# A change to a kernel

A Trainium2 kernel in Tile for eight cores. Each change is traced through the code before it is run; then its result is given, and at the end why.

## The inputs

From the reference program:

~~~python
kernel_name = 'mk_metaformer_d1_conv_nhwc256_r2_9c6d52'
~~~

The reference program's inputs, by name, type and shape, before any split over the cores:

~~~text
x: bfloat16 [1, 256, 64, 128]
L0_conv_protein_pair: bfloat16 [1, 256, 256, 64]
L0_conv_compound_pair: bfloat16 [1, 64, 64, 64]
L0_conv_z_mask: bfloat16 [1, 256, 64, 1]
L0_conv_ln_w: bfloat16 [128]
L0_conv_ln_b: bfloat16 [128]
L0_conv_lnc_w: bfloat16 [64]
L0_conv_lnc_b: bfloat16 [64]
L0_conv_gate_w: bfloat16 [128, 64]
L0_conv_gate_b: bfloat16 [64]
L0_conv_lin_w: bfloat16 [128, 64]
L0_conv_lin_b: bfloat16 [64]
L0_conv_eg_w: bfloat16 [128, 128]
L0_conv_eg_b: bfloat16 [128]
L0_conv_as_w: bfloat16 [64, 128]
L0_conv_as_b: bfloat16 [128]
L0_ffn_Wr: bfloat16 [128, 8]
L0_ffn_br: bfloat16 [8]
L0_ffn_ln_g: bfloat16 [8, 128]
L0_ffn_ln_b: bfloat16 [8, 128]
L0_ffn_W1: bfloat16 [8, 128, 512]
L0_ffn_b1: bfloat16 [8, 512]
L0_ffn_W2: bfloat16 [8, 512, 128]
L0_ffn_b2: bfloat16 [8, 128]
~~~

## The kernel

This version passes the check below. Parts that the changes do not touch are left out, as marked.

~~~python
import concourse.bass as bass
import concourse.tile as tile
from concourse import mybir
from concourse.masks import make_identity
BF = mybir.dt.bfloat16
F32 = mybir.dt.float32
AF = mybir.ActivationFunctionType
OP = mybir.AluOpType
AX = mybir.AxisListType
CORES = ("core_a", "core_b", "hbm")
GROUPS = [list(range(8))]
I32 = mybir.dt.int32
C0 = 0.25
# ... lines 14 to 21 left out
def bc(ap, shape):
    return ap.to_broadcast(shape)
def kernel(tc, ins, outs):
    nc = tc.nc
    V, S, G, T, Y = nc.vector, nc.scalar, nc.gpsimd, nc.tensor, nc.sync
# ... lines 27 to 29 left out
    ins = {k: v[tuple(slice(None) for _ in v.shape)] for k, v in ins.items()}
# ... lines 31 to 37 left out
    ):
        xs = cst.tile([128, 2, 8, 128], BF, name="xs")
# ... lines 40 to 46 left out
        wr = cst.tile([128, 8], BF, name="wr")
        br = cst.tile([1, 8], BF, name="br")
        cp = cst.tile([64, 64, 8], BF, name="cp")
        vrow = cst.tile([18, 128], BF, name="vrow")
        asw = cst.tile([64, 128], BF, name="asw")
        asb = cst.tile([1, 128], BF, name="asb")
        b1 = cst.tile([1, 8, 512], BF, name="b1")
        b2d = cst.tile([128, 4, 128], BF, name="b2d")
        ident = cst.tile([128, 128], BF, name="ident")
        make_identity(nc, ident[:])
        G.dma_start(out=bcat[:, 0:64], in_=ins[p + "gate_b"].unsqueeze(0))
        G.dma_start(out=bcat[:, 64:192], in_=ins[p + "eg_b"].unsqueeze(0))
        G.dma_start(out=bcat[:, 192:256], in_=ins[p + "lin_b"].unsqueeze(0))
        G.dma_start(out=msk[:], in_=ins[p + "z_mask"][0].rearrange("(h p) j o -> p h (j o)", p=128))
        for h in range(2):
            Y.dma_start(out=xs[:, h], in_=x[h])
        S.dma_start(out=vz[0:1, :], in_=ins[p + "ln_w"].unsqueeze(0))
        S.dma_start(out=vz[1:2, :], in_=ins[p + "ln_b"].unsqueeze(0))
        S.dma_start(out=wcat[:, 0:64], in_=ins[p + "gate_w"])
        S.dma_start(out=wcat[:, 64:192], in_=ins[p + "eg_w"])
        S.dma_start(out=wcat[:, 192:256], in_=ins[p + "lin_w"])
        S.dma_start(out=wr[:], in_=ins[f + "Wr"])
# ... lines 69 to 75 left out
        for k in range(2):
            Y.dma_start(out=vrow[16:17, 64 * k:64 * k + 64], in_=ins[p + "lnc_w"].unsqueeze(0))
            Y.dma_start(out=vrow[17:18, 64 * k:64 * k + 64], in_=ins[p + "lnc_b"].unsqueeze(0))
        Y.dma_start(out=asw[:], in_=ins[p + "as_w"])
        Y.dma_start(out=asb[:], in_=ins[p + "as_b"].unsqueeze(0))
        Y.dma_start(out=br[:], in_=ins[f + "br"].unsqueeze(0))
        Y.dma_start(out=b1[:].rearrange("p e h -> p (e h)"), in_=ins[f + "b1"].rearrange("e h -> (e h)").unsqueeze(0))
        S.preload_act_table(AF.Gelu)
        orow = cst.tile([1, 2, 128], BF, name="orow")
        V.memset(orow[:, 0], 1.0 / (128 * C0))
        V.memset(orow[:, 1], 1.0)
        c0 = cst.tile([128, 1], F32, name="c0")
        V.memset(c0[:], C0)
        ones = cst.tile([128, 128], BF, name="ones")
        G.memset(ones[:], 1.0)
        mh = cst.tile([128, 16], F32, name="mh")
        G.tensor_scalar(out=mh[:], in0=msk[:].rearrange("p h j -> p (h j)"), scalar1=0.5, scalar2=0.0, op0=OP.mult, op1=OP.add)
        mhx = cst.tile([128, 16, 64], BF, name="mhx")
        G.tensor_copy(out=mhx[:], in_=bc(mh[:].unsqueeze(2), [128, 16, 64]))
        G.memset(b2d[:], 0.0)
        for t in range(4):
            o = 64 * (t % 2) + 8 * t
            Y.dma_start(out=b2d[o:o + 8, t, :], in_=ins[f + "b2"])
        tag = cst.tile([128, 8, 8], I32, name="tag")
        G.iota(tag[:], pattern=[[0, 8], [-1, 8]], base=7, channel_multiplier=0)
        it = cst.tile([128, 64], F32, name="it")
        G.iota(it[:], pattern=[[1, 64]], base=-256, channel_multiplier=0, allow_small_or_imprecise_dtypes=True)
        islot = cst.tile([128, 64, 8], BF, name="islot")
        G.tensor_copy(out=islot[:], in_=bc(it[:].unsqueeze(2), [128, 64, 8]))
        pslot = cst.tile([128, 1], F32, name="pslot")
        for k in range(2):
            G.iota(pslot[64 * k:64 * k + 64, :], pattern=[[0, 1]], base=-256, channel_multiplier=1, allow_small_or_imprecise_dtypes=True)
        tri = cst.tile([128, 128], BF, name="tri")
        G.memset(tri[:], 1.0)
        G.affine_select(out=tri[:], in_=tri[:], pattern=[[1, 128]], compare_op=OP.is_gt, fill=0.0, base=0, channel_multiplier=-1)
        cpT = cst.tile([128, 4, 2, 64], BF, name="cpT")
        G.memset(cpT[:], 0.0)
        asd = cst.tile([128, 2, 128], BF, name="asd")
        G.memset(asd[:], 0.0)
        def tp_tile():
            return ps.tile([128, 1024], BF, tag="tp", name="tp")
        def tpf_tile():
            return ps.tile([128, 512], F32, tag="tp", name="tpf")
        def mm_tile():
            return ps.tile([128, 1024], F32, tag="mm", name="mm")
        def y_tile(dt=F32):
            return ps.tile([128, 512 if dt == F32 else 1024], dt, tag="y", name="y")
        def ln_chain(s, n, nt, specs, rs, nm):
            w = nt * len(specs)
            me, mo, qe, qo = s[:, :, 1], s[:, :, 4], s[:, :, 2], s[:, :, 5]
            d = wk.tile([128, nt], F32, tag=f"d{nt}", name="d")
# ... lines 127 to 149 stand in the diff
            return mt
        st = cst.tile([128, 16, 6], F32, name="st")
        send1 = [cst.tile([128, 8, 8, 8], BF, name=f"send1_{h}") for h in range(2)]
        recv1 = [cst.tile([128, 8, 8, 8], BF, name=f"recv1_{h}") for h in range(2)]
        send2 = [cst.tile([128, 8, 8, 8], BF, name=f"send2_{h}") for h in range(2)]
        recv2 = [cst.tile([128, 8, 8, 8], BF, name=f"recv2_{h}") for h in range(2)]
        gm = cst.tile([128, 2, 8, 128], BF, name="gm")
        ppT = cst.tile([128, 8, 2, 256], BF, name="ppT")
        w1 = cst.tile([128, 8, 512], BF, name="w1")
        wz = cst.tile([128, 256], BF, name="wz")
        csb = cst.tile([128, 16], F32, name="csb")
        lgx = cst.tile([128, 2, 8, 8], F32, name="lgx")
        asbc = cst.tile([128, 128], BF, name="asbc")
        flat = lambda t: t[:].rearrange("p r a b -> p r (a b)")
        with (
            tc.collective(replica_groups=GROUPS, shared_outs=[t[:] for t in recv1 + recv2], sems=4) as cc,
            tc.manual_schedule(engines={mybir.EngineType.PE}),
        ):
            def send(k, dst, src):
                return cc.remote_dma_broadcast_einops(flat(dst), flat(src), remote_sem=cc.sems[k], rearrange="R p S f -> S p R f")
            vt = tp_tile()
            T.transpose(vt[:, 0:2], vz[:], ident[0:2, 0:2])
            vec = cst.tile([128, 2], F32, name="vecz")
            S.copy(out=vec[:], in_=vt[:, 0:2])
            sg = cst.tile([128, 2], F32, name="sgz")
            S.activation(out=sg[:, 0:1], in_=vec[:, 0:1], func=AF.Identity, scale=-1.0 / 128)
            S.activation(out=sg[:, 1:2], in_=vec[:, 1:2], func=AF.Identity, scale=1.0 / (128 * C0), bias=sg[:, 0:1])
            mz = cst.tile([128, 128], BF, name="mz")
            S.activation(out=mz[:], in_=ident[:], func=AF.Identity, scale=vec[:, 0:1], bias=sg[:, 1:2])
            rr, nms = [], []
            for h in range(2):
                for j in range(8):
# ... lines 182 to 188 stand in the diff
            for h in range(2):
                xt = y_tile(BF)
                for j in range(8):
                    T.transpose(xt[:, 128 * j:128 * j + 128], xs[:, h, j], ident[:])
                xr = wk.tile([128, 1024], BF, tag="xr", name="xr")
                S.copy(out=xr[:], in_=xt[:])
                xrs.append(xr)
            m = mm_tile()
            T.matmul(m[:, 0:256], mz[:], wcat[:], start=True, stop=False)
            T.matmul(m[:, 0:256], orow[:, 0], bcat[:], start=False, stop=True)
            S.copy(out=wz[:], in_=m[:, 0:256])
            def pair_T(c):
                pt = y_tile(BF)
                ptv = pt[:].rearrange("p (c k i) -> p c k i", c=2, k=2)
                for k in range(2):
                    for kh in range(2):
                        for ih in range(2):
                            T.transpose(ptv[:, k, kh, 128 * ih:128 * ih + 128], pp[:, ih, 128 * kh:128 * kh + 128, c + k], ident[:])
                S.copy(out=ppT[:, c], in_=ptv[:, 0])
# ... lines 208 to 210 left out
            def normalise(h):
                xh = wk.tile([128, 8, 128], BF, tag="xh", name="xh")
                for j in range(8):
                    (G if j in (2, 4, 7) else V).tensor_scalar(out=xh[:, j], in0=xs[:, h, j], scalar1=nms[h][:, j:j + 1], scalar2=rr[h][:, j:j + 1], op0=OP.add, op1=OP.mult)
                xt = tp_tile()
                xT = wk.tile([128, 1024], BF, tag="xT", name="xT")
                for j in range(8):
                    T.transpose(xt[:, 128 * j:128 * j + 128], xh[:, j], ident[:])
                S.activation(out=xT[:, 0:512], in_=xt[:, 0:512], func=AF.Identity, bias=c0[:], scale=1.0)
                V.tensor_scalar(out=xT[:, 512:1024], in0=xt[:, 512:1024], scalar1=C0, scalar2=None, op0=OP.add)
                xTs.append(xT)
            def gates_mm(h):
                ab = wk.tile([128, 8, 64], BF, tag="ab", name="ab")
                te = wk.tile([128, 8, 192], BF, tag="te", name="te")
                for q in range(2):
                    m = mm_tile()
                    mv = m[:].rearrange("p (t c) -> p t c", t=4)
                    for k in range(4):
                        j = 4 * q + k
                        T.matmul(mv[:, k], xTs[h][:, 128 * j:128 * j + 128], wz[:], start=True, stop=True)
                    js = slice(4 * q, 4 * q + 4)
                    S.activation(out=te[:, js], in_=mv[:, :, 0:192], func=AF.Tanh, scale=0.5)
                    V.scalar_tensor_tensor(out=ab[:, js], in0=te[:, js, 0:64], scalar=1.0, in1=mhx[:, 8 * h + 4 * q:8 * h + 4 * q + 4], op0=OP.add, op1=OP.mult)
                    V.tensor_tensor(out=send1[h][:, :, js, :].rearrange("p s j c -> p j s c"), in0=ab[:, js].rearrange("p j (s c) -> p j s c", s=8),
                                    in1=mv[:, :, 192:256].rearrange("p j (s c) -> p j s c", s=8), op=OP.mult)
                inc1.append(send(h, recv1[h], send1[h]))
                for j in range(8):
                    G.tensor_scalar(out=gm[:, h, j], in0=te[:, j, 64:192], scalar1=1.0, scalar2=mh[:, h * 8 + j:h * 8 + j + 1], op0=OP.add, op1=OP.mult)
# ... lines 239 to 245 left out
            ct = y_tile(BF)
            for c in range(8):
                q, k = divmod(c, 2)
                T.transpose(ct[64 * k:64 * k + 64, 64 * q:64 * q + 64], cp[:, :, c], ident[0:64, 0:64])
            for k in range(2):
                V.tensor_copy(out=cpT[64 * k:64 * k + 64, :, k, :], in_=ct[64 * k:64 * k + 64, 0:256].rearrange("p (q j) -> p q j", q=4))
            for c in range(2, 8, 2):
                pair_T(c)
            m = y_tile()
            for h in range(2):
                for j in range(8):
                    T.matmul(m[:, 64 * h + 8 * j:64 * h + 8 * j + 8], xrs[h][:, 128 * j:128 * j + 128], wr[:], start=True, stop=True)
            T.matmul(m[:, 128:136], ones[:], wr[:], start=True, stop=True)
# ... lines 259 to 264 stand in the diff
                for c in range(8):
                    q, k = divmod(c, 2)
                    T.transpose(at[64 * k:64 * k + 64, 128 * q:128 * q + 128],
                                recv1[ih][:, :, :, c].rearrange("p r j -> p (r j)"), ident[:])
                abT = wk.tile([128, 4, 128], BF, tag="abT", name="abT")
                S.copy(out=abT[:], in_=at[:, 0:512].rearrange("p (q i) -> p q i", q=4))
                bl = mm_tile()
                bv = bl[:, 0:512].rearrange("p (c j) -> p c j", c=8)
                for c in range(8):
                    for kh in range(2):
                        T.matmul(bv[:, c], ppT[:, c, kh, 128 * ih:128 * ih + 128],
                                 recv1[kh][:, :, :, c].rearrange("p r j -> p (r j)"), start=(c == 0 and kh == 0), stop=False, skip_group_check=True)
                for q in range(4):
                    T.matmul(bv[:, 2 * q:2 * q + 2], abT[:, q], cpT[:, q], start=False, stop=(q == 3), skip_group_check=True)
                src = bl[:, 0:512].rearrange("p (c r j) -> p r j c", c=8, r=8)
                V.tensor_copy(out=send2[ih][:, 0:4], in_=src[:, 0:4])
                S.copy(out=send2[ih][:, 4:8], in_=src[:, 4:8])
# ... lines 282 to 308 stand in the diff
        pw = cst.tile([128, 4, 64], BF, name="pw")
        cmax = cst.tile([128, 4], BF, name="cmax")
        fin = cst.tile([128, 16, 128], BF, name="fin")
# ... lines 312 to 425 stand in the diff
            m = mm_tile()
            for c in range(4):
                T.matmul(m[:, 256 * c:256 * c + 256], w1[:, e, 128 * c:128 * c + 128], xcs[g][:, e].rearrange("p k s -> p (k s)"), start=True, stop=True)
            ht = hb.tile([128, 4, 256], BF, tag="ht", name="ht")
            hts[g, e] = ht
            S.activation(out=ht[:], in_=m[:].rearrange("p (c t) -> p c t", c=4), func=AF.Gelu)
        def down(g, e, y):
            ht = hts.pop((g, e))
            for q in range(2):
                o = y[:, 256 * (e % 2) + 128 * q:256 * (e % 2) + 128 * q + 128]
# ... lines 436 to 457 stand in the diff
                (recv,) = cc.sems
                inc = cc.remote_dma_broadcast_einops(every[:], fv.rearrange("p j d -> p (j d)"), remote_sem=recv, repeat="R p f -> S p R f")
                cc.wait_inc(recv, inc, acquire=[every[:]])
            h, j0 = divmod(t0, 8)
            ov = out[0, 128 * h:128 * h + 128].rearrange("p (r j) d -> p r j d", r=8)
            Y.dma_start(out=ov[:, :, j0:j0 + nt, :], in_=every[:].rearrange("p r (j d) -> p r j d", j=nt))
        def fullest():
            call = wk.tile([128, 8, 2], BF, tag="call", name="call", bufs=1)
            cm = wk.tile([128, 2], BF, tag="cm", name="cm", bufs=1)
            V.tensor_reduce(out=cm[:], in_=bc(cmax[:, 0:3].unsqueeze(1), [128, 2, 3]), axis=AX.X, op=OP.max)
            with tc.collective(replica_groups=GROUPS, shared_outs=[call[:]], sems=1) as cc:
                (recv,) = cc.sems
                inc = cc.remote_dma_broadcast_einops(call[:], cm[:], remote_sem=recv, repeat="R p f -> S p R f")
                cc.wait_inc(recv, inc, acquire=[call[:]])
# ... lines 472 to 526 stand in the diff
                        y = y_tile()
                    up(g, e)
                    down(g, e, y)
                    if e % 2:
                        S.copy(out=ysb[g][:, e - 1:e + 1].rearrange("p e q d -> p (e q d)"), in_=y[:])
                combine(g, 0, 2, True)
~~~

## The check

Each version is built for the chip and then run in the instruction-level simulator with its race detector on. The run must end, and the outputs must be finite and agree with the reference within bounds. A version can fail by a data race, a semaphore race, a deadlock, NaN or inf, wrong values, a read of memory that it has not written, or a refusal by the build. The simulator fills memory that was never written with NaN and refuses most reads of bytes that still belong to an earlier tile. Tile gives a tile its slot at its first write; tiles of one tag take their slots in the order in which the code first writes them, while other ready work may be reordered; a deadlock over slots is found when the kernel is built. The race detector takes semaphore waits and drains, with what follows from them, as order. Queue order serves between TensorE's matmuls and transposes, except in the row-tile case below; on another engine it does not order a compute instruction's write after an earlier compute instruction's read, whatever the distance. It also counts as data races, when nothing orders them, two engines on one PSUM bank and 32-partition quadrant, reads included; two matmuls from different row tiles of one tiling mode into one bank and quadrant; and two Pool instructions in which different Q7 cores both read or both write the same 16 partitions, the cores being counted from each operand's start partition. A wait on an engine's compute instruction covers its earlier compute instructions. Most reads of SBUF or PSUM bytes last written under another tensor's name are refused, padding included.

## Change 1, to the kernel above

~~~diff
--- before.py
+++ after.py
@@ -127,23 +127,35 @@
             q = wk.tile([128, nt], F32, tag=f"q{nt}", name="q")
             v = wk.tile([128, w], F32, tag=f"v{w}", name="v")
             a = wk.tile([128, w], F32, tag=f"a{w}", name="a")
-            V.tensor_tensor(out=d[:], in0=me, in1=mo, op=OP.subtract)
-            V.tensor_tensor(out=q[:], in0=qe, in1=qo, op=OP.add)
+            L = []
+            TT = lambda o, i0, i1, op: L.append(lambda: V.tensor_tensor(out=o, in0=i0, in1=i1, op=op))
+            TS = lambda o, i0, s1, s2, op0, op1=OP.bypass: L.append(lambda: V.tensor_scalar(out=o, in0=i0, scalar1=s1, scalar2=s2, op0=op0, **({} if s2 is None else {"op1": op1})))
+            ST = lambda o, i0, sc, i1, op0, op1: L.append(lambda: V.scalar_tensor_tensor(out=o, in0=i0, scalar=sc, in1=i1, op0=op0, op1=op1))
+            TT(d[:], me, mo, OP.subtract)
+            TT(q[:], qe, qo, OP.add)
             for k, (mul, eps) in enumerate(specs):
                 sl = slice(nt * k, nt * k + nt)
-                V.scalar_tensor_tensor(out=v[:, sl], in0=d[:], scalar=0.25 * mul, in1=d[:], op0=OP.mult, op1=OP.mult)
-                V.tensor_scalar(out=a[:, sl], in0=q[:], scalar1=mul / n, scalar2=eps, op0=OP.mult, op1=OP.add)
-            V.tensor_tensor(out=v[:], in0=v[:], in1=a[:], op=OP.add)
-            V.tensor_scalar(out=rs.bitcast(I32), in0=v[:].bitcast(I32), scalar1=-0.5, scalar2=float(0x5F3759DF), op0=OP.mult, op1=OP.add)
+                ST(v[:, sl], d[:], 0.25 * mul, d[:], OP.mult, OP.mult)
+                TS(a[:, sl], q[:], mul / n, eps, OP.mult, OP.add)
             if nm is not None:
-                V.tensor_tensor(out=nm, in0=me, in1=mo, op=OP.add)
-                V.tensor_scalar(out=nm, in0=nm, scalar1=-0.5, scalar2=None, op0=OP.mult)
-            V.tensor_tensor(out=v[:], in0=v[:], in1=rs, op=OP.mult)
-            V.scalar_tensor_tensor(out=a[:], in0=v[:], scalar=0.5, in1=rs, op0=OP.mult, op1=OP.mult)
-            V.scalar_tensor_tensor(out=rs, in0=a[:], scalar=-1.5, in1=rs, op0=OP.add, op1=OP.mult)
-            V.scalar_tensor_tensor(out=v[:], in0=a[:], scalar=-1.5, in1=v[:], op0=OP.add, op1=OP.mult)
-            V.scalar_tensor_tensor(out=a[:], in0=v[:], scalar=0.5, in1=rs, op0=OP.mult, op1=OP.mult)
-            V.scalar_tensor_tensor(out=rs, in0=a[:], scalar=-1.5, in1=rs, op0=OP.add, op1=OP.mult)
+                TT(nm, me, mo, OP.add)
+            TT(v[:], v[:], a[:], OP.add)
+            if nm is not None:
+                TS(nm, nm, -0.5, None, OP.mult)
+            TS(rs.bitcast(I32), v[:].bitcast(I32), -0.5, float(0x5F3759DF), OP.mult, OP.add)
+            TT(v[:], v[:], rs, OP.mult)
+            ST(a[:], v[:], 0.5, rs, OP.mult, OP.mult)
+            ST(rs, a[:], -1.5, rs, OP.add, OP.mult)
+            ST(v[:], a[:], -1.5, v[:], OP.add, OP.mult)
+            ST(a[:], v[:], 0.5, rs, OP.mult, OP.mult)
+            ST(rs, a[:], -1.5, rs, OP.add, OP.mult)
+            return L
+        def run(*lists):
+            lists = [list(l) for l in lists]
+            while any(lists):
+                for l in lists:
+                    if l:
+                        l.pop(0)()
         def fold_mat(eng, g, s, nm):
             mt = cst.tile([128, 128], BF, name=nm)
             eng.tensor_scalar(out=mt[:], in0=ident[:], scalar1=g, scalar2=s, op0=OP.mult, op1=OP.add)
@@ -182,7 +194,7 @@
                     V.bn_stats(out=st[:, h * 8 + j], in_=xs[:, h, j])
                 nm = wk.tile([128, 8], F32, tag="nm8", name="nm")
                 r = wk.tile([128, 8], F32, tag="r8", name="r")
-                ln_chain(st[:, h * 8:h * 8 + 8], 128, 8, [(1.0 + 1e-5, 1e-11)], r[:], nm[:])
+                run(ln_chain(st[:, h * 8:h * 8 + 8], 128, 8, [(1.0 + 1e-5, 1e-11)], r[:], nm[:]))
                 rr.append(r)
                 nms.append(nm)
             xrs = []
@@ -259,6 +271,28 @@
             T.matmul(m[:, 136:144], orow[:, 1], br[:], start=True, stop=True)
             V.tensor_copy(out=lgx[:].rearrange("p h j e -> p (h j e)"), in_=m[:, 0:128])
             V.tensor_copy(out=csb[:], in_=m[:, 128:144])
+            vt = y_tile(BF)
+            T.transpose(vt[:, 0:18], vrow[:], ident[0:18, 0:18])
+            vec = cst.tile([128, 18], F32, name="vece")
+            V.tensor_copy(out=vec[:], in_=vt[:, 0:18])
+            sge = cst.tile([128, 8], F32, name="sge")
+            se = cst.tile([128, 8], F32, name="se")
+            V.tensor_scalar(out=sge[:], in0=vec[:, 0:8], scalar1=-1.0 / 128, scalar2=None, op0=OP.mult)
+            V.scalar_tensor_tensor(out=se[:], in0=vec[:, 8:16], scalar=1.0 / (128 * C0), in1=sge[:], op0=OP.mult, op1=OP.add)
+            mc = cst.tile([64, 128], BF, name="mc")
+            lb = cst.tile([64, 128], BF, name="lb")
+            for k in range(2):
+                V.tensor_scalar(out=mc[:, 64 * k:64 * k + 64], in0=ident[0:64, 0:64], scalar1=-1.0 / 64, scalar2=vec[0:64, 16:17], op0=OP.add, op1=OP.mult)
+            V.tensor_scalar(out=lb[:], in0=ones[0:64, :], scalar1=vec[0:64, 17:18], scalar2=None, op0=OP.mult)
+            m = y_tile()
+            T.matmul(m[:, 0:128], mc[:], asw[:], start=True, stop=True)
+            T.matmul(m[:, 128:256], lb[:], asw[:], start=True, stop=False)
+            T.matmul(m[:, 128:256], orow[:, 1], asb[:], start=False, stop=True)
+            for k in range(2):
+                sl = slice(64 * k, 64 * k + 64)
+                S.copy(out=asd[sl, k], in_=m[sl, 0:128])
+            S.copy(out=asbc[:], in_=m[:, 128:256])
+            mes = [fold_mat(G, vec[:, e:e + 1], se[:, e:e + 1], f"me{e}") for e in range(8)]
             inc2 = []
             for ih in range(2):
                 at = tp_tile()
@@ -282,27 +316,6 @@
                 inc2.append(send(2 + ih, recv2[ih], send2[ih]))
             for ih in range(2):
                 cc.wait_inc(cc.sems[2 + ih], inc2[ih], acquire=[recv2[ih][:]])
-            vt = y_tile(BF)
-            T.transpose(vt[:, 0:18], vrow[:], ident[0:18, 0:18])
-            vec = cst.tile([128, 18], F32, name="vece")
-            V.tensor_copy(out=vec[:], in_=vt[:, 0:18])
-            sge = cst.tile([128, 8], F32, name="sge")
-            se = cst.tile([128, 8], F32, name="se")
-            V.tensor_scalar(out=sge[:], in0=vec[:, 0:8], scalar1=-1.0 / 128, scalar2=None, op0=OP.mult)
-            V.scalar_tensor_tensor(out=se[:], in0=vec[:, 8:16], scalar=1.0 / (128 * C0), in1=sge[:], op0=OP.mult, op1=OP.add)
-            mc = cst.tile([64, 128], BF, name="mc")
-            lb = cst.tile([64, 128], BF, name="lb")
-            for k in range(2):
-                V.tensor_scalar(out=mc[:, 64 * k:64 * k + 64], in0=ident[0:64, 0:64], scalar1=-1.0 / 64, scalar2=vec[0:64, 16:17], op0=OP.add, op1=OP.mult)
-            V.tensor_scalar(out=lb[:], in0=ones[0:64, :], scalar1=vec[0:64, 17:18], scalar2=None, op0=OP.mult)
-            m = y_tile()
-            T.matmul(m[:, 0:128], mc[:], asw[:], start=True, stop=True)
-            T.matmul(m[:, 128:256], lb[:], asw[:], start=True, stop=False)
-            T.matmul(m[:, 128:256], orow[:, 1], asb[:], start=False, stop=True)
-            for k in range(2):
-                sl = slice(64 * k, 64 * k + 64)
-                S.copy(out=asd[sl, k], in_=m[sl, 0:128])
-            S.copy(out=asbc[:], in_=m[:, 128:256])
         tt = cst.tile([128, 16, 128], F32, name="tt")
         xf = cst.tile([128, 16, 128], BF, name="xf")
         sel = cst.tile([128, 16, 8], BF, name="sel")
@@ -312,114 +325,128 @@
         st2 = cst.tile([128, 16, 6], F32, name="st2")
         st3 = cst.tile([128, 16, 6], F32, name="st3")
         rows = [dr.tile([64, 128], BF, name=f"rows{g}") for g in range(4)]
-        xcs, pwts = {}, {}
-        def conv_out(t0, nt, ptile):
-            h, j0 = divmod(t0, 8)
-            ts = slice(t0, t0 + nt)
-            rv = recv2[h]
-            s2, s3 = st2[:, ts], st3[:, ts]
-            early = t0 < 8
-            bl = wk.tile([128, nt, 64], BF, tag=f"bl{nt}", name="bl")
-            for k in range(0, nt, 4):
-                (S.copy if early else G.tensor_copy)(out=bl[:, k:k + 4].rearrange("p j (d c) -> p j d c", d=8), in_=rv[:, :, j0 + k:j0 + k + 4, :].rearrange("p d j c -> p j d c"))
-            for k in range(nt):
-                V.bn_stats(out=s2[:, k], in_=rv[:, :, j0 + k, :])
-            r = wk.tile([128, nt], F32, tag=f"r{nt}", name="r")
-            ln_chain(s2, 64, nt, [(1.0, 1e-5)], r[:], None)
-            cu = wk.tile([128, nt, 128], BF, tag="cu4" if nt == 4 else "xh", name="cu")
-            cv = wk.tile([128, nt, 128], BF, tag="cv4" if nt == 4 else "xr", name="cv")
-            for k0 in range(0, nt, 4):
+        xcs, pwts, mys = {}, {}, {}
+        class unit:
+            def __init__(self, t0, nt):
+                self.t0, self.nt = t0, nt
+                self.h, self.j0 = divmod(t0, 8)
+                self.s2, self.s3 = st2[:, t0:t0 + nt], st3[:, t0:t0 + nt]
+                w = lambda sh, tag, dt=F32: wk.tile([128] + sh, dt, tag=f"{tag}{nt}", name=tag)
+                self.r, self.nm, self.r2, self.nr = w([nt], "r"), w([nt], "nm"), w([2 * nt], "r2"), w([nt], "nr")
+                self.bl = w([nt, 64], "bl", BF)
+                big = lambda t4, t8: wk.tile([128, nt, 128], BF, tag=t4 if nt == 4 else t8, name=t4)
+                self.cu, self.cv, self.cT = big("cu4", "xh"), big("cv4", "xr"), big("cT4", "xT")
+                self.lg, self.l2, self.mx, self.ms = w([nt, 8], "lg"), w([nt, 8], "l2"), w([nt, 8], "mx"), w([nt], "ms")
+                self.ti = w([nt, 8], "ti", I32)
+                self.m = {}
+            def bn(self):
+                return [lambda k=k: V.bn_stats(out=self.s2[:, k], in_=recv2[self.h][:, :, self.j0 + k, :]) for k in range(self.nt)]
+            def c1(self):
+                return ln_chain(self.s2, 64, self.nt, [(1.0, 1e-5)], self.r[:], None)
+            def blc(self, k0, eng):
+                (S.copy if eng is S else eng.tensor_copy)(out=self.bl[:, k0:k0 + 4].rearrange("p j (d c) -> p j d c", d=8),
+                                                          in_=recv2[self.h][:, :, self.j0 + k0:self.j0 + k0 + 4, :].rearrange("p d j c -> p j d c"))
+            def tr(self, k0):
                 bt = tp_tile()
                 for k in range(2):
-                    T.transpose(bt[:, 128 * k:128 * k + 128], bl[:, k0 + 2 * k:k0 + 2 * k + 2].rearrange("p a b -> p (a b)"), ident[:])
-                bT = wk.tile([128, 256], BF, tag="bT", name="bT")
-                S.copy(out=bT[:], in_=bt[:, 0:256])
-                m = ptile()
+                    T.transpose(bt[:, 128 * k:128 * k + 128], self.bl[:, k0 + 2 * k:k0 + 2 * k + 2].rearrange("p a b -> p (a b)"), ident[:])
+                self.bT = wk.tile([128, 256], BF, tag="bT", name="bT")
+                S.copy(out=self.bT[:], in_=bt[:, 0:256])
+            def um(self, k0, ptile):
+                m = self.m[k0] = ptile()
                 for k in range(2):
-                    um = T.matmul(m[:, 256 * k:256 * k + 256], bT[:, 128 * k:128 * k + 128], asd[:].rearrange("p a b -> p (a b)"), start=True, stop=True)
-                for k in range(4):
-                    V.scalar_tensor_tensor(out=cu[:, k0 + k], in0=m[:, 128 * k:128 * k + 128], scalar=r[:, k0 + k:k0 + k + 1], in1=asbc[:], op0=OP.mult, op1=OP.add)
-                V.tensor_tensor(out=cv[:, k0:k0 + 4], in0=cu[:, k0:k0 + 4], in1=gm[:, h, j0 + k0:j0 + k0 + 4], op=OP.mult)
-                for k in range(k0, k0 + 4, 2):
-                    (V if early and k == 0 else G).tensor_tensor(out=tt[:, t0 + k:t0 + k + 2], in0=cv[:, k:k + 2], in1=xs[:, h, j0 + k:j0 + k + 2], op=OP.add)
-                for k in range(k0, k0 + 4):
-                    V.bn_stats(out=s3[:, k], in_=tt[:, t0 + k])
-            nm = wk.tile([128, nt], F32, tag=f"nm{nt}", name="nm")
-            r2 = wk.tile([128, 2 * nt], F32, tag=f"r2{nt}", name="r2")
-            ln_chain(s3, 128, nt, [(1.0 + 1e-5, 1e-10), (1.0, 1e-5)], r2[:], nm[:])
-            for k in range(nt):
-                (V if k % 4 == 0 or early and k % 2 == 0 else G).tensor_scalar(out=xf[:, t0 + k], in0=tt[:, t0 + k], scalar1=nm[:, k:k + 1], scalar2=r2[:, k:k + 1], op0=OP.add, op1=OP.mult)
-            cT = wk.tile([128, nt, 128], BF, tag="cT4" if nt == 4 else "xT", name="cT")
-            for k0 in range(0, nt, 4):
+                    T.matmul(m[:, 256 * k:256 * k + 256], self.bT[:, 128 * k:128 * k + 128], asd[:].rearrange("p a b -> p (a b)"), start=True, stop=True)
+            def cus(self, k0):
+                m = self.m[k0]
+                return [lambda k=k: V.scalar_tensor_tensor(out=self.cu[:, k0 + k], in0=m[:, 128 * k:128 * k + 128], scalar=self.r[:, k0 + k:k0 + k + 1], in1=asbc[:], op0=OP.mult, op1=OP.add)
+                        for k in range(4)]
+            def cvs(self, k0, e0, e1):
+                j = self.j0 + k0
+                V.tensor_tensor(out=self.cv[:, k0:k0 + 4], in0=self.cu[:, k0:k0 + 4], in1=gm[:, self.h, j:j + 4], op=OP.mult)
+                for k, eng in ((2, e1), (0, e0)):
+                    eng.tensor_tensor(out=tt[:, self.t0 + k0 + k:self.t0 + k0 + k + 2], in0=self.cv[:, k0 + k:k0 + k + 2], in1=xs[:, self.h, j + k:j + k + 2], op=OP.add)
+            def s3s(self, k0):
+                return [lambda k=k: V.bn_stats(out=self.s3[:, k0 + k], in_=tt[:, self.t0 + k0 + k]) for k in range(4)]
+            def c2(self):
+                sh = [128, self.nt, 8]
+                L = ln_chain(self.s3, 128, self.nt, [(1.0 + 1e-5, 1e-10), (1.0, 1e-5)], self.r2[:], self.nm[:])
+                return L[:-2] + [lambda: V.tensor_tensor(out=self.l2[:], in0=bc(self.nm[:].unsqueeze(2), sh), in1=bc(csb[:, 0:8].unsqueeze(1), sh), op=OP.mult)] + L[-2:-1] + [
+                    lambda: V.tensor_tensor(out=self.lg[:], in0=self.l2[:], in1=lgx[:, self.h, self.j0:self.j0 + self.nt], op=OP.add)] + L[-1:]
+            def ct(self, k0, eng):
                 ctp = tp_tile()
                 for k in range(4):
-                    T.transpose(ctp[:, 128 * k:128 * k + 128], cv[:, k0 + k], ident[:])
-                S.copy(out=cT[:, k0:k0 + 4], in_=ctp[:, 0:512].rearrange("p (k d) -> p k d", k=4))
-            ml = ptile()
-            for k in range(nt):
-                T.matmul(ml[:, 8 * k:8 * k + 8], cT[:, k], wr[:], start=True, stop=True)
-            sh = [128, nt, 8]
-            lg = wk.tile(sh, F32, tag=f"lg{nt}", name="lg")
-            l2 = wk.tile(sh, F32, tag=f"l2{nt}", name="l2")
-            V.tensor_tensor(out=lg[:], in0=ml[:, 0:8 * nt].rearrange("p (j e) -> p j e", j=nt), in1=lgx[:, h, j0:j0 + nt], op=OP.add)
-            V.tensor_tensor(out=l2[:], in0=bc(nm[:].unsqueeze(2), sh), in1=bc(csb[:, 0:8].unsqueeze(1), sh), op=OP.mult)
-            V.tensor_tensor(out=lg[:], in0=lg[:], in1=l2[:], op=OP.add)
-            V.tensor_tensor(out=lg[:], in0=lg[:], in1=bc(r2[:, nt:2 * nt].unsqueeze(2), sh), op=OP.mult)
-            V.tensor_tensor(out=lg[:], in0=lg[:], in1=bc(csb[:, 8:16].unsqueeze(1), sh), op=OP.add)
-            return um, lg, l2
-        def route(t0, nt, lg, l2):
-            sh = [128, nt, 8]
-            lgi = lg[:].bitcast(I32)
-            ti = wk.tile(sh, I32, tag=f"ti{nt}", name="ti")
-            V.tensor_scalar(out=ti[:], in0=lgi, scalar1=31, scalar2=7, op0=OP.arith_shift_right, op1=OP.bitwise_and)
-            V.tensor_tensor(out=ti[:], in0=ti[:], in1=tag[:, 0:nt], op=OP.bitwise_xor)
-            V.scalar_tensor_tensor(out=lgi, in0=lgi, scalar=-8, in1=ti[:], op0=OP.bitwise_and, op1=OP.bitwise_or)
-            mx = wk.tile(sh, F32, tag=f"mx{nt}", name="mx")
-            for k in range(nt):
-                V.max(out=mx[:, k], in_=lg[:, k])
-            sl = sel[:, t0:t0 + nt]
-            V.tensor_tensor(out=sl, in0=lg[:], in1=bc(mx[:, :, 1:2], sh), op=OP.is_ge)
-            mp = tpf_tile()
-            T.matmul(mp[:, 0:8 * nt], tri[:], sl.rearrange("p j e -> p (j e)"), start=True, stop=True)
-            T.matmul(mp[:, 8 * nt:16 * nt], ones[:], sl.rearrange("p j e -> p (j e)"), start=True, stop=True)
-            V.tensor_reduce(out=cmax[:, t0 // 4:t0 // 4 + 1], in_=mp[:, 8 * nt:16 * nt], axis=AX.X, op=OP.max)
-            pv = pw[:, t0 // 4:(t0 + nt) // 4, 32:64]
-            V.scalar_tensor_tensor(out=pv, in0=sl.rearrange("p (g j) e -> p g (j e)", j=4), scalar=-256.0, in1=mp[:, 0:8 * nt].rearrange("p (g x) -> p g x", x=32), op0=OP.mult, op1=OP.add)
-            ms = wk.tile([128, nt], F32, tag=f"ms{nt}", name="ms")
-            V.tensor_tensor(out=ms[:], in0=mx[:, :, 0], in1=mx[:, :, 1], op=OP.add)
-            V.scalar_tensor_tensor(out=lg[:], in0=bc(ms[:].unsqueeze(2), sh), scalar=-0.5, in1=lg[:], op0=OP.mult, op1=OP.add)
-            S.activation(out=l2[:], in_=lg[:], func=AF.Tanh)
-            V.scalar_tensor_tensor(out=pw[:, t0 // 4:(t0 + nt) // 4, 0:32], in0=l2[:].rearrange("p (g j) e -> p g (j e)", j=4), scalar=1.0, in1=sl.rearrange("p (g j) e -> p g (j e)", j=4), op0=OP.add, op1=OP.mult)
-        def dispatch(g):
-            xc = wk.tile([128, 8, 4, 64], BF, tag="xc", name="xc")
-            xcs[g] = xc
-            for k in range(4):
-                pm = wk.tile([128, 64, 8], BF, tag="pm", name="pm", bufs=4)
-                V.tensor_tensor(out=pm[:], in0=islot[:], in1=bc(pw[:, g, 32 + 8 * k:40 + 8 * k].unsqueeze(1), [128, 64, 8]), op=OP.is_equal)
-                m = tpf_tile()
-                T.matmul(m[:], xf[:, 4 * g + k], pm[:].rearrange("p s e -> p (s e)"), start=True, stop=True)
-                o, i_ = xc[:, :, k, :].rearrange("p e s -> p s e"), m[:].rearrange("p (s e) -> p s e", s=64)
-                if k % 2 == 0:
-                    S.activation(out=o, in_=i_, func=AF.Identity, bias=c0[:], scale=1.0)
-                else:
-                    V.tensor_scalar(out=o, in0=i_, scalar1=C0, scalar2=None, op0=OP.add)
+                    T.transpose(ctp[:, 128 * k:128 * k + 128], self.cv[:, k0 + k], ident[:])
+                (S.copy if eng is S else eng.tensor_copy)(out=self.cT[:, k0:k0 + 4], in_=ctp[:, 0:512].rearrange("p (k d) -> p k d", k=4))
+            def mls(self, ptile):
+                self.ml = ptile()
+                for k in range(self.nt):
+                    T.matmul(self.ml[:, 8 * k:8 * k + 8], self.cT[:, k], wr[:], start=True, stop=True)
+            def nrs(self):
+                V.tensor_tensor(out=self.nr[:], in0=self.nm[:], in1=self.r2[:, 0:self.nt], op=OP.mult)
+            def xfs(self, engs):
+                for k, eng in enumerate(engs):
+                    o, i_ = xf[:, self.t0 + k], tt[:, self.t0 + k]
+                    if eng is S:
+                        S.activation(out=o, in_=i_, func=AF.Identity, scale=self.r2[:, k:k + 1], bias=self.nr[:, k:k + 1])
+                    else:
+                        eng.tensor_scalar(out=o, in0=i_, scalar1=self.nm[:, k:k + 1], scalar2=self.r2[:, k:k + 1], op0=OP.add, op1=OP.mult)
+            def lgs(self):
+                nt, lg, sh = self.nt, self.lg, [128, self.nt, 8]
+                return [lambda: V.tensor_tensor(out=lg[:], in0=self.ml[:, 0:8 * nt].rearrange("p (j e) -> p j e", j=nt), in1=lg[:], op=OP.add),
+                        lambda: V.tensor_tensor(out=lg[:], in0=lg[:], in1=bc(self.r2[:, nt:2 * nt].unsqueeze(2), sh), op=OP.mult),
+                        lambda: V.tensor_tensor(out=lg[:], in0=lg[:], in1=bc(csb[:, 8:16].unsqueeze(1), sh), op=OP.add)]
+            def top(self):
+                nt, lg, ti, mx, sh = self.nt, self.lg, self.ti, self.mx, [128, self.nt, 8]
+                lgi = lg[:].bitcast(I32)
+                self.sl = sel[:, self.t0:self.t0 + nt]
+                return [lambda: V.tensor_scalar(out=ti[:], in0=lgi, scalar1=31, scalar2=7, op0=OP.arith_shift_right, op1=OP.bitwise_and),
+                        lambda: V.tensor_tensor(out=ti[:], in0=ti[:], in1=tag[:, 0:nt], op=OP.bitwise_xor),
+                        lambda: V.scalar_tensor_tensor(out=lgi, in0=lgi, scalar=-8, in1=ti[:], op0=OP.bitwise_and, op1=OP.bitwise_or)] + [
+                        lambda k=k: V.max(out=mx[:, k], in_=lg[:, k]) for k in range(nt)] + [
+                        lambda: V.tensor_tensor(out=self.sl, in0=lg[:], in1=bc(mx[:, :, 1:2], sh), op=OP.is_ge)]
+            def slots(self):
+                nt, sl, g0, g1 = self.nt, self.sl, self.t0 // 4, (self.t0 + self.nt) // 4
+                mp = tpf_tile()
+                T.matmul(mp[:, 0:8 * nt], tri[:], sl.rearrange("p j e -> p (j e)"), start=True, stop=True)
+                T.matmul(mp[:, 8 * nt:16 * nt], ones[:], sl.rearrange("p j e -> p (j e)"), start=True, stop=True)
+                V.scalar_tensor_tensor(out=pw[:, g0:g1, 32:64], in0=sl.rearrange("p (g j) e -> p g (j e)", j=4), scalar=-256.0, in1=mp[:, 0:8 * nt].rearrange("p (g x) -> p g x", x=32), op0=OP.mult, op1=OP.add)
+                return [lambda: V.tensor_reduce(out=cmax[:, g0:g0 + 1], in_=mp[:, 8 * nt:16 * nt], axis=AX.X, op=OP.max)]
+            def weights(self):
+                nt, sl, g0, g1, sh = self.nt, self.sl, self.t0 // 4, (self.t0 + self.nt) // 4, [128, self.nt, 8]
+                V.tensor_tensor(out=self.ms[:], in0=self.mx[:, :, 0], in1=self.mx[:, :, 1], op=OP.add)
+                V.scalar_tensor_tensor(out=self.lg[:], in0=bc(self.ms[:].unsqueeze(2), sh), scalar=-0.5, in1=self.lg[:], op0=OP.mult, op1=OP.add)
+                S.activation(out=self.l2[:], in_=self.lg[:], func=AF.Tanh)
+                return [lambda: V.scalar_tensor_tensor(out=pw[:, g0:g1, 0:32], in0=self.l2[:].rearrange("p (g j) e -> p g (j e)", j=4), scalar=1.0, in1=sl.rearrange("p (g j) e -> p g (j e)", j=4), op0=OP.add, op1=OP.mult)]
+        def onehots(g):
+            xcs[g] = wk.tile([128, 8, 4, 64], BF, tag="xc", name="xc")
+            pms = [wk.tile([128, 64, 8], BF, tag="pm", name="pm", bufs=4) for k in range(4)]
+            return [lambda k=k: V.tensor_tensor(out=pms[k][:], in0=islot[:], in1=bc(pw[:, g, 32 + 8 * k:40 + 8 * k].unsqueeze(1), [128, 64, 8]), op=OP.is_equal) for k in range(4)], pms
+        def gather(g, pms, k):
+            m = tpf_tile()
+            T.matmul(m[:], xf[:, 4 * g + k], pms[k][:].rearrange("p s e -> p (s e)"), start=True, stop=True)
+            o, i_ = xcs[g][:, :, k, :].rearrange("p e s -> p s e"), m[:].rearrange("p (s e) -> p s e", s=64)
+            if k % 2 == 0:
+                S.activation(out=o, in_=i_, func=AF.Identity, bias=c0[:], scale=1.0)
+            else:
+                V.tensor_scalar(out=o, in0=i_, scalar1=C0, scalar2=None, op0=OP.add)
         def back(g):
             wt = tp_tile()
             for k in range(2):
                 T.transpose(wt[64 * k:64 * k + 64, 0:128], pw[:, g], ident[:])
             wgT = wk.tile([128, 128], BF, tag="wgT", name="wgT")
-            S.copy(out=wgT[:], in_=wt[:, 0:128])
+            V.tensor_copy(out=wgT[:], in_=wt[:, 0:128])
             Y.dma_start(out=rows[g][:], in_=wgT[0:64])
             pb = wk.tile([128, 4, 1024], BF, tag="pb", name="pb", bufs=1)
             rv_ = rows[g][:].rearrange("(w q r e) t -> r w q e t", w=2, q=2, r=2)
             for k in range(2):
                 Y.dma_start(out=pb[64 * k:64 * k + 64], in_=bc(rv_[k].rearrange("w q e t -> (w q) (e t)").unsqueeze(0), [64, 4, 1024]))
-            pwt = wk.tile([128, 2, 8, 128], BF, tag="pwt", name="pwt")
-            pwts[g] = pwt, wgT
+            pwts[g] = wk.tile([128, 2, 8, 128], BF, tag="pwt", name="pwt"), wgT, pb
+        def ways(g, engs):
+            pwt, _, pb = pwts[g]
             pv = pwt[:].rearrange("p q e t -> p q (e t)")
-            V.tensor_scalar(out=pv, in0=pb[:, 2:4], scalar1=pslot[:], scalar2=None, op0=OP.is_equal)
             for k in range(2):
-                V.tensor_tensor(out=pv[:, k], in0=pv[:, k], in1=pb[:, k], op=OP.mult)
+                V.tensor_scalar(out=pv[:, k], in0=pb[:, 2 + k], scalar1=pslot[:], scalar2=None, op0=OP.is_equal)
+                engs[k].tensor_tensor(out=pv[:, k], in0=pv[:, k], in1=pb[:, k], op=OP.mult)
         steps = [(g, e) for g in range(4) for e in range(8)]
         hts, ysb = {}, {}
         def up(g, e):
@@ -436,22 +463,27 @@
                 for c in range(4):
                     T.matmul(o, ht[:, c, 128 * q:128 * q + 128], w2[:, e, c], start=(c == 0), stop=(c == 3))
         def combine(g, q0, nq, again):
-            m = mm_tile()
-            pwt, wgT = pwts[g]
-            for q in range(nq):
-                for r in range(2):
-                    o = m[:, 512 * r + 128 * q:512 * r + 128 * q + 128]
-                    sl = slice(64 * r, 64 * r + 64)
-                    if not again:
-                        T.matmul(o, wgT[sl], b2d[sl, 2 * (q0 + q) + r], start=True, stop=False)
-                    for e in range(8):
-                        T.matmul(o, pwt[sl, q0 + q, e], ysb[g][sl, e, q0 + q], start=(again and e == 0), stop=(e == 7))
+            combine_mm(g, q0, nq, range(8), again)
+            deliver(g, q0, nq, again)
+        def combine_mm(g, q0, nq, es, again=False):
+            pwt, wgT, _ = pwts[g]
+            if es[0] == 0:
+                mys[g, q0] = [tpf_tile() for r in range(2)]
+            for e in es:
+                for q in range(nq):
+                    for r in range(2):
+                        o = mys[g, q0][r][:, 128 * q:128 * q + 128]
+                        sl = slice(64 * r, 64 * r + 64)
+                        if e == 0 and not again:
+                            T.matmul(o, wgT[sl], b2d[sl, 2 * (q0 + q) + r], start=(q == 0), stop=False, skip_group_check=True)
+                        T.matmul(o, pwt[sl, q0 + q, e], ysb[g][sl, e, q0 + q], start=(again and e == 0 and q == 0), stop=(e == 7), skip_group_check=True)
+        def deliver(g, q0, nq, again=False):
             nt = 2 * nq
             t0 = 4 * g + 2 * q0
             fv = fin[:, t0:t0 + nt]
             base = fv if again else tt[:, t0:t0 + nt]
             for r in range(2):
-                V.scalar_tensor_tensor(out=fv.rearrange("p (q r) d -> p r q d", r=2)[:, r], in0=m[:, 512 * r:512 * r + 128 * nq].rearrange("p (q d) -> p q d", q=nq), scalar=0.5,
+                V.scalar_tensor_tensor(out=fv.rearrange("p (q r) d -> p r q d", r=2)[:, r], in0=mys[g, 0][r][:, 128 * q0:128 * q0 + 128 * nq].rearrange("p (q d) -> p q d", q=nq), scalar=0.5,
                                        in1=base.rearrange("p (q r) d -> p r q d", r=2)[:, r], op0=OP.mult, op1=OP.add)
             every = wk.tile([128, 8, 128 * nt], BF, tag=f"every{nt}", name="every")
             with tc.collective(replica_groups=GROUPS, shared_outs=[every[:]], sems=1) as cc:
@@ -472,55 +504,156 @@
             big = wk.tile([128, 1], I32, tag="big", name="big", bufs=1)
             V.tensor_reduce(out=big[:], in_=call[:].rearrange("p r f -> p (r f)"), axis=AX.X, op=OP.max)
             return big
-        um0, *l0 = conv_out(0, 4, tpf_tile)
-        _, *l1 = conv_out(4, 4, mm_tile)
-        route(0, 4, *l0)
-        dispatch(0)
-        mes = [fold_mat(G, vec[:, e:e + 1], se[:, e:e + 1], f"me{e}") for e in range(8)]
         def fold_w1(e):
             m = y_tile()
             T.matmul(m[:], mes[e][:], w1r[:, e], start=True, stop=False)
             T.matmul(m[:], orow[:, 0], b1[:, e], start=False, stop=True)
             S.copy(out=w1[:, e].rearrange("p (c k) -> p k c", c=4), in_=m[:].rearrange("p (k c) -> p k c", c=4))
-        with tc.issue_after(um0.ins):
-            for e in range(8):
+        E = mybir.EngineType
+        with tc.manual_schedule(engines={E.PE, E.DVE, E.Activation, E.Pool, E.SP}):
+            u0, u1, u2 = unit(0, 4), unit(4, 4), unit(8, 8)
+            for e in range(4):
                 fold_w1(e)
-        route(4, 4, *l1)
-        dispatch(1)
-        with tc.manual_schedule(engines={mybir.EngineType.SP}):
+            u0.blc(0, S)
+            u0.tr(0)
+            u0.um(0, mm_tile)
+            u1.blc(0, S)
+            u1.tr(0)
+            u1.um(0, mm_tile)
+            for e in range(4, 6):
+                fold_w1(e)
+            run(u0.bn())
+            run(u0.c1(), u1.bn())
+            run(u0.cus(0))
+            u0.cvs(0, V, G)
+            u0.ct(0, S)
+            u0.mls(mm_tile)
+            for e in range(6, 8):
+                fold_w1(e)
+            run(u0.s3s(0))
+            run(u0.c2(), u1.c1())
+            u0.nrs()
+            u0.xfs([S] * 4)
+            run(u0.lgs())
+            run(u0.top(), u1.cus(0))
+            cm = u0.slots()
+            oh, pm = onehots(0)
+            run(oh)
+            u1.cvs(0, G, G)
+            for k in range(4):
+                gather(0, pm, k)
+            u1.ct(0, V)
+            run(cm)
+            pl = u0.weights()
+            run(u1.s3s(0))
+            run(pl)
+            state = {}
+            def extra(n):
+                if n == 0:
+                    run(u1.c2(), u2.bn())
+                    u1.mls(tpf_tile)
+                    run(u1.lgs(), u2.c1()[0:0])
+                    u1.xfs([G, V, G, G])
+                    u2.blc(0, G)
+                    u2.blc(4, G)
+                    run(u1.top(), u2.c1())
+                elif n == 1:
+                    cm = u1.slots()
+                    pl = u1.weights()
+                    run(cm + pl)
+                    oh, state[1] = onehots(1)
+                    run(oh)
+                    back(0)
+                elif n == 2:
+                    for k in range(4):
+                        gather(1, state[1], k)
+                    u2.tr(0)
+                elif n == 3:
+                    u2.um(0, tpf_tile)
+                    run(u2.cus(0))
+                    u2.tr(4)
+                elif n == 4:
+                    u2.cvs(0, G, G)
+                    u2.um(4, tpf_tile)
+                    run(u2.cus(4))
+                elif n == 5:
+                    u2.cvs(4, G, G)
+                    u2.ct(0, V)
+                    run(u2.s3s(0))
+                elif n == 6:
+                    u2.ct(4, V)
+                    run(u2.s3s(4))
+                    ways(0, (V, V))
+                    back(1)
+                elif n == 7:
+                    u2.mls(tpf_tile)
+                    run(u2.c2())
+                    run(u2.lgs())
+                elif n == 8:
+                    u2.xfs([V, G] * 4)
+                    run(u2.top())
+                elif n == 9:
+                    cm = u2.slots()
+                    pl = u2.weights()
+                    run(cm + pl)
+                    oh, state[2] = onehots(2)
+                    run(oh)
+                elif n == 10:
+                    for k in range(4):
+                        gather(2, state[2], k)
+                    state["big"] = fullest()
+                elif n == 11:
+                    ways(1, (V, G))
+                    back(2)
+                elif n == 15:
+                    oh, state[3] = onehots(3)
+                    run(oh)
+                elif n == 16:
+                    for k in range(4):
+                        gather(3, state[3], k)
+                elif n == 17:
+                    ways(2, (V, G))
+                    back(3)
+                elif n == 22:
+                    ways(3, (V, V))
+                elif n in (27, 29, 31):
+                    combine_mm(3, 0, 2, range(n - 27, n - 25))
             up(*steps[0])
             for n, (g, e) in enumerate(steps):
                 if e == 0:
                     ysb[g] = wk.tile([128, 8, 2, 128], BF, tag="ysb", name="ysb")
-                if (g, e) == (0, 1):
-                    back(0)
-                    _, *l2 = conv_out(8, 8, tpf_tile)
-                if (g, e) == (0, 5):
-                    route(8, 8, *l2)
-                if (g, e) in ((0, 6), (1, 6), (2, 2)):
-                    back(g + 1)
-                if (g, e) in ((1, 2), (2, 1)):
-                    dispatch(g + 1)
+                if n + 1 < len(steps):
+                    up(*steps[n + 1])
+                extra(n)
                 if e % 2 == 0:
                     y = y_tile()
-                if n + 1 < len(steps):
-                    up(*steps[n + 1])
                 down(g, e, y)
                 if e % 2:
-                    S.copy(out=ysb[g][:, e - 1:e + 1].rearrange("p e q d -> p (e q d)"), in_=y[:])
-                if e == 0 and g > 0:
+                    ev = ysb[g][:, e - 1:e + 1].rearrange("p e q d -> p (e q d)")
+                    if n == 31:
+                        S.copy(out=ev[:, 0:256], in_=y[:, 0:256])
+                        V.tensor_copy(out=ev[:, 256:512], in_=y[:, 256:512])
+                    elif g < 2:
+                        S.copy(out=ev, in_=y[:])
+                    else:
+                        V.tensor_copy(out=ev, in_=y[:])
+                if e == 1 and g > 0:
                     combine(g - 1, 0, 2, False)
-                if (g, e) == (1, 4):
-                    big = fullest()
-            combine(3, 0, 1, False)
-            combine(3, 1, 1, False)
+            combine_mm(3, 0, 2, range(6, 8))
+            deliver(3, 0, 1)
+            deliver(3, 1, 1)
+            big = state["big"]
         rv = nc.values_load(big[0:1, 0:1], min_val=0, max_val=128)
         with tc.If(rv > CAP):
             V.tensor_scalar(out=islot[:], in0=islot[:], scalar1=64.0, scalar2=None, op0=OP.add)
             V.tensor_scalar(out=pslot[:], in0=pslot[:], scalar1=64.0, scalar2=None, op0=OP.add)
             for g in range(4):
-                dispatch(g)
+                oh, pm = onehots(g)
+                run(oh)
+                for k in range(4):
+                    gather(g, pm, k)
                 back(g)
+                ways(g, (V, V))
                 ysb[g] = wk.tile([128, 8, 2, 128], BF, tag="ysb", name="ysb")
                 for e in range(8):
                     if e % 2 == 0:
~~~

### Trace

1. Hunks in order.
 - `ln_chain` now returns a list of deferred Vector calls, and `run` interleaves such lists (tags d/q/v/a, `rs`, `nm`).
 - The stats loop wraps the chain in `run`.
 - The block `vt`, `vec`, `sge`, `se`, `mc`, `lb`, `asd`, `asbc`, with `mes` added, moves ahead of the second exchange (tag y).
 - `conv_out`, `route` and `dispatch` become class `unit`, `onehots` and `gather` (tags tp, mm, xc, pm, r/nm/lg families). `back` is split from `ways` (tags wgT, pb, pwt).
 - `combine` becomes `combine_mm` plus `deliver`; it takes two tp tiles where it took one mm tile.
 - The main loop runs under `manual_schedule` for PE, DVE, Activation, Pool and SP, with work placed by `extra(n)`. `combine` moves from e == 0 to e == 1, `back(3)` to n = 17, and the final copies are split over S and V. The If body follows the new names.

2. Do the deferred lambdas bind late? `TT`, `TS` and `ST` take their operands as parameters, and the loops use `lambda k=k`. The dropped `op1` goes only with `s2 is None`. In the chain, `nm` is added, then scaled by -0.5, and `rs` is written before its first use. Values are unchanged.

3. Does the split in `c2` break order? The chain has 2+4+1+1+1+1+6 = 16 entries; `L[:-2]` includes both `nm` writes, so `l2 = nm*csb` reads a finished `nm`. `lg = l2 + lgx` then gains `ml` in `lgs`. `nr` is read only by `u0.xfs([S] * 4)`, after `u0.nrs()`. `u2.c1()[0:0]` makes tiles that are never written; with a slot given at first write they take none. This closes.

4. Does the moved block read unwritten bytes? `vrow`, `asw`, `asb`, `ones` and `orow` are filled at the top, and `asd` is zeroed by G with its diagonal blocks written by S. `mes` reads `vec` and `se`, written just above. PE order stays in code order. This closes.

5. Accumulation bits in `combine_mm`. Bank r: e=0, q=0 has `start=(q == 0)`, clearing the bank over all four quadrants; q=1 starts with the flag off onto clear bits and overwrites. Later e values add. The Trainium skill page on PSUM describes this idiom for groups on disjoint columns. Row tile r writes only `mys[g, q0][r]`, a bank of its own, so two row tiles do not meet. For g = 3: n=27 uses e 0,1 (copied at n=25), n=29 uses 2,3 (copied at 27), n=31 uses 4,5 (copied at 29), and the rest follow. This closes.

6. Split copy at n=31: S reads `y[:, 0:256]` and V reads `y[:, 256:512]`, one bank and two readers. The skill's PSUM page counts that as a collision if unordered. Both are reads of one tile, and Tile serialises same-bank pairs of two engines within a tensor. This closes.

7. `pb` has `bufs=1`: back(0) n=1, ways(0) n=6 before back(1) n=6; ways(1) before back(2) at 11; ways(2) before back(3) at 17; ways(3) at 22. Each write follows the last read in code order. This closes.

8. The early tp tiles. The pool line is left out. PSUM has eight banks; mm needs two tiles (u1's `um` is live on V until after `u0.lgs`, while `u0.mls` takes another), so mm uses four banks. Two each for tp and y fill the rest, which is the even reading. `mp` of u0 is held until `run(cm)`, after gathers 0..3 and `u1.ct`; these rotate through the other free slot, as slots come from a free pool. No cycle here.

9. The `wgT` slots in V's fixed order. Writes are at n = 1, 6, 11, 17; the last readers are the combines at n = 9, 17, 25 and the tail. The wk pool's `bufs` is in left-out lines; pb overrides with 1 and pm with 4, and live pairs such as `xrs` need at least 2. At two slots, wgT2 (n=11) takes wgT0's slot after combine(0) at n=9: fine. wgT3 (n=17) needs wgT1's slot, and wgT1 is read by `T.matmul(o, wgT[sl], ...)` in combine(1).

10. Which comes first at n=17? The loop calls `extra(n)`, then `down`, then, for `e == 1 and g > 0`, `combine(g - 1, ...)`. So `extra(17)` runs `back(3)`: PE writes `wt` in a tp slot and `V.tensor_copy(out=wgT[:], in_=wt[:, 0:128])` must wait for wgT1's release. PE goes on to down(17) and then `combine_mm(1)`, which needs two tp tiles: `[tpf_tile() for r in range(2)]`.

11. Can PE finish combine(1)? `wt` holds one of two tp slots until V's copy reads it. The first bank takes the other slot; the r=1 bank needs `wt`'s slot. So PE waits on V's copy, and V's copy waits on the matmuls of combine(1) that read wgT1. V cannot pass the copy, as DVE is in the manual schedule. With two wk slots and two tp slots this is a closed cycle. The old code had combine(1) at n=16 and back(3) at n=18, and `combine` took an mm tile, so it did not meet this.

12. Other rings at two slots: `pwt` is first written in `ways`, ways(2) at 17 needing pwt0 (combine(0), n=9) and ways(3) at 22 needing pwt1 (combine(1), n=17): fine. `ysb[2]` is written at n=17 after ysb[0] was read at 9. `xc` for g=3 at n=16 follows up(15), issued at n=14. These all fit two slots; only wgT does not.

13. `fullest` at n=10 reads `cmax[:, 0:3]`, whose column 2 is written in extra(9) by the eight-tile reduce. This closes.

14. Weighing: values, races and memory reads close. The remaining fault is the n=17 cycle between `wgT`, `wt` and the two `mys` tiles, certain if wk holds two and tp holds two, and absent if wk holds three. The wk count is not printed. Forecast: a slot deadlock found at the build, with a pass if the pool is deeper.

Verdict before the run: it deadlocks (chance of passing: 43 in 100).

### Result

The version deadlocked.

~~~text
concourse.bass_interp.DeadlockException: Deadlock detected!
Tile tpf_1497 (needed by I-1500, InstMatmult from kernel.py::478) is waiting for a slot of tag 'tp' of pool 'ps' (bufs=2); all of that tag's slots are held by tp_1477, tpf_1496.
Tile wgT_1480 (needed by I-1481, InstTensorCopy from kernel.py::437) is waiting for a slot of tag 'wgT' (without tag= or offset=, a tile's tag is its name) of pool 'wk' (bufs=2); all of that tag's slots are held by wgT_1114, wgT_1348.
If the tiles on a line above must be live at the same time, raise bufs= for their tag or give some of them another tag.
Core 0, ins I-1482, InstDMACopy from kernel.py::438 deadlocked waiting for instruction I-1481, InstTensorCopy from kernel.py::437 to complete in instruction I-1482
Core 0, ins I-1484, InstDMACopy from kernel.py::442 deadlocked waiting for instruction I-1482, InstDMACopy from kernel.py::438 to complete in instruction I-1484
Core 0, ins I-1485, InstDMACopy from kernel.py::442 deadlocked waiting for instruction I-1482, InstDMACopy from kernel.py::438 to complete in instruction I-1485
Core 0, ins I-1485, InstDMACopy from kernel.py::442 deadlocked waiting for instruction I-1484, InstDMACopy from kernel.py::442 to start in instruction I-1485
Core 0, ins I-1495, InstTensorCopy from kernel.py::639 deadlocked waiting for instruction I-1481, InstTensorCopy from kernel.py::437 to start in instruction I-1495
Core 0, ins I-1501, InstMatmult from kernel.py::479 deadlocked waiting for instruction I-1500, InstMatmult from kernel.py::478 to start in instruction I-1501
Core 0, ins I-1502, InstMatmult from kernel.py::478 deadlocked waiting for instruction I-1501, InstMatmult from kernel.py::479 to start in instruction I-1502
Core 0, ins I-1503, InstMatmult from kernel.py::479 deadlocked waiting for instruction I-1502, InstMatmult from kernel.py::478 to start in instruction I-1503
[cut]
~~~

## Trying a fix

Steps 9 to 11 found it: `tp_1477` is `wt`, `tpf_1496` the r=0 bank, `tpf_1497` the missing r=1 bank. `wgT_1480` waits for `wgT_1348`, which combine(1) reads. The repair must issue combine(1) before `back(3)`; n=18 does so, before ways(3).

~~~diff
--- before.py
+++ after.py
@@ -614,4 +614,5 @@
                 elif n == 17:
                     ways(2, (V, G))
+                elif n == 18:
                     back(3)
                 elif n == 22:
~~~

At n=18 the matmuls of combine(1) and both reads in its `deliver` stand earlier in PE and V order, so a wgT slot and the tp slots come free. `pb` was read by ways(2) at 17 and is next read by ways(3) at 22. No buffer grows. Tags pwt, ysb and every still fit two slots. The build stopped here, so a later race or wrong value may have been hidden, though the recount finds none. Chance of passing: 82 in 100.

The patched version passed the check.

The run confirms that `back(3)` at n=18 clears the deadlock and hides no second fault; the patched version was not run on a chip. One reading is wrong: "`wgT_1348`, which combine(1) reads". The numbers rise in program order, and group 0's slot had to be released before a third wgT could be held, so `wgT_1114` is group 1's, which combine(1) reads, and `wgT_1348` group 2's, which combine(2) reads. The patch cures the cycle and takes back only the move of `back(3)` from n=18 to n=17. The words "must issue combine(1) before `back(3)`" are too strict: by the slot count, `bufs=3` on wgT would also break the cycle, which is untested.

## Why change 1 failed

The deciding rule is Tile's: a slot is reused only after the old tile's last reader. The message shows which slots are held, and the code shows which reader comes last.

Before the change, the last reader of group 1's wgT was issued two steps ahead of `back(3)`, and its combine took no tp tile.

On a chip. The build stops while the instructions are being ordered, so no program exists and nothing reaches a chip.

On a chip. The build stops while the instructions are being ordered, so no program exists and nothing reaches a chip.

The trace in hindsight. The forecast was right, and steps 9 to 11 decided it. One detail of step 9 is false: group 3's `wgT` is last read at n=27, where `combine_mm` takes e=0, and not in the tail; the cycle does not turn on it.

Steps 8, 9 and 11 rested on left-out pool lines, taking two slots for tp and two for wgT. The message prints `bufs=2` for both, which settles the doubt in step 14 about a deeper pool. The patched version passed, which bears out step 14's view that values, races and memory reads close for the check.

To carry over. When a change moves a tile's first write ahead of the last reader of the slot it will reuse, count that tag's slots. Then check whether that reader, or anything it must wait for, in turn waits for the stalled instruction, for example through a slot that the stalled instruction's input still holds.
